# A change to a kernel

A Trainium2 kernel in raw Bass. Each change is traced through the code before it is run; then its result is given, and at the end why.

## The inputs

From the reference program:

~~~python
kernel_name = 'mk_macaron_d1_jaxref_r8_993668'
_drawn_inputs = setup_inputs
def setup_inputs(seed: int=0):
    np.random.seed(seed)
    _w = jnp.asarray
    def _L0_attn_setup():
        import jax, jax.numpy as jnp
        import numpy as np
        BASE_FREQUENCY = 10000.0
        LRP = 17
        MIN_L = 1.0 - LRP / 100.0
        SDT_L = (BASE_FREQUENCY - MIN_L * BASE_FREQUENCY) * 2.0
        ARM_ATTENTION = 2.0
        HEADS_DIM = 64
        def _nrope(xs, base, angle_range):
            N, T, d = xs.shape
            half = d // 2
            inv_freq = base ** (-jnp.arange(half, dtype=jnp.float32) / half)
            pos = jnp.arange(T, dtype=jnp.float32)
            scale = angle_range / jnp.maximum(T - 1, 1)
            ang = pos[:, None] * inv_freq[None, :] * scale
            cos, sin = (jnp.cos(ang), jnp.sin(ang))
            x1, x2 = (xs[..., :half], xs[..., half:])
            return jnp.concatenate([x1 * cos - x2 * sin, x1 * sin + x2 * cos], axis=-1)
        key = jax.random.key(seed)
        ks = jax.random.split(key, 9)
        B, T, E = (4, 128, 128)
        x = jax.random.normal(ks[0], (B, T, E), dtype=jnp.float32)
        def w(k):
            return jax.random.normal(k, (E, E), dtype=jnp.float32) * 0.02
        z = jnp.zeros((E,), dtype=jnp.float32)
        return {'x': x, 'Wq': w(ks[1]), 'bq': z, 'Wk': w(ks[2]), 'bk': z, 'Wv': w(ks[3]), 'bv': z, 'Wo': w(ks[4]), 'bo': z, 'nrope_freq': jnp.zeros((1,), dtype=jnp.float32)}
    _L0_attn_in = _L0_attn_setup()
    def _L0_ffn_setup():
        import jax, jax.numpy as jnp
        import numpy as np
        INT8_MAX = 127.0
        def _absmax_scale(x, axes):
            amax = jnp.max(jnp.abs(x), axis=axes, keepdims=True)
            return jnp.maximum(amax, 1e-12) / INT8_MAX
        key = jax.random.key(seed)
        k1, k2 = jax.random.split(key)
        lhs = jax.random.normal(k1, (4, 1024, 128), dtype=jnp.float32)
        rhs = jax.random.normal(k2, (128, 128), dtype=jnp.float32)
        return {'lhs': lhs, 'rhs': rhs}
    _L0_ffn_in = _L0_ffn_setup()
    _d = {'L0_attn_x': _L0_attn_in['x'], 'L0_attn_Wq': _L0_attn_in['Wq'], 'L0_attn_bq': _L0_attn_in['bq'], 'L0_attn_Wk': _L0_attn_in['Wk'], 'L0_attn_bk': _L0_attn_in['bk'], 'L0_attn_Wv': _L0_attn_in['Wv'], 'L0_attn_bv': _L0_attn_in['bv'], 'L0_attn_Wo': _L0_attn_in['Wo'], 'L0_attn_bo': _L0_attn_in['bo'], 'L0_attn_nrope_freq': _L0_attn_in['nrope_freq'], 'L0_ffn_rhs': _L0_ffn_in['rhs']}
    _x0 = _d['L0_attn_x']
    _d['L0_attn_x'] = jax.random.normal(jax.random.fold_in(jax.random.key(seed), 1), (8, 512, 128), dtype=_x0.dtype)
    del _x0
    return _d
def setup_inputs(seed=0):
    import zlib
    import numpy as np
    out = dict(_drawn_inputs(seed))
    spreads = {'L0_attn_bq': (0.0, 0.8),
     'L0_attn_bk': (0.0, 0.8),
     'L0_attn_bv': (0.0, 0.8),
     'L0_attn_bo': (0.0, 0.469)}
    factors = {'L0_attn_Wq': 8.0, 'L0_attn_Wk': 8.0, 'L0_attn_Wv': 8.0, 'L0_attn_Wo': 8.0}
    for name, (base, spread) in spreads.items():
        noise = np.random.default_rng([zlib.crc32(name.encode()), seed]).standard_normal(out[name].shape)
        drawn = base * np.exp(spread * noise) if base else spread * noise
        out[name] = jnp.asarray(drawn.astype(out[name].dtype))
    for name, factor in factors.items():
        out[name] = (out[name] * factor).astype(out[name].dtype)
    return out
~~~

## The kernel

This version passes the check below. Parts that the changes do not touch are left out, as marked.

~~~python
import concourse.bass as bass
from concourse import mybir
from contextlib import ExitStack
import math
F32 = mybir.dt.float32
F32R = mybir.dt.float32r
BF16 = mybir.dt.bfloat16
ALU = mybir.AluOpType
ACT = mybir.ActivationFunctionType
AX = mybir.AxisListType
BASE_FREQUENCY = 10000.0
MIN_L = 1.0 - 17 / 100.0
SDT_L = (BASE_FREQUENCY - MIN_L * BASE_FREQUENCY) * 2.0
INT8_MAX = 127.0
LN_EPS = 1e-5
ROUND = 1.5 * 2.0 ** 23
PI_BELOW = 3.1415925
def macaron_block(nc, x_d, wq_d, bq_d, wk_d, bk_d, wv_d, bv_d, wo_d, bo_d, freq_d, rhs_d, out_d):
    NB, T, E = x_d.shape
    P = 128
    NT = T // P
    HD = 64
    H = E // HD
    HALF = HD // 4
    SCALE = 1.0 / math.sqrt(HD)
    VW = 96
# ... lines 27 to 30 left out
    with ctx:
        def sb(name, shape, dt=F32):
            return ctx.enter_context(nc.sbuf_tensor(name, shape, dt))
        def pb(name):
            return ctx.enter_context(nc.psum_tensor(name, [P, 512], F32))
        def sem(name):
            return ctx.enter_context(nc.semaphore(name))
        ident = sb("ident", [P, P])
        ident_r = sb("ident_r", [P, P], F32R)
        ident_b = sb("ident_b", [P, P], BF16)
# ... lines 41 to 67 left out
        cos2 = sb("cos2", [P, NT, H, 2, HALF])
        sin2 = sb("sin2", [P, NT, H, 2, HALF])
        half_pow = sb("half_pow", [P, 2 * NT])
        X = sb("X", [P, NB * NT, E])
# ... lines 72 to 82 left out
        f_q = sb("f_q", [P, 2 * NT, E], BF16)
        f_qt = sb("f_qt", [P, 2 * NT, P], BF16)
# ... lines 85 to 90 left out
        a_xn = sb("a_xn", [P, NT, E])
        xnT = sb("xnT", [P, T])
        qk = sb("qk", [P, 2, NT, E])
        rope_c = sb("rope_c", [P, 2, NT * H, 2 * HALF])
        rope_s = sb("rope_s", [P, 2, NT * H, 2, HALF])
        q_hi = sb("q_hi", [P, NT, H, 2, HD], F32R)
        q_lo = sb("q_lo", [P, H, NT, HD + 1], F32R)
        k_hl = sb("k_hl", [P, NT, H, 2, HD], F32R)
        AQ = [sb(f"AQ{h}", [P, T], F32R) for h in range(H)]
        AK = [sb(f"AK{h}", [P, T], F32R) for h in range(H)]
        BQ = [sb(f"BQ{h}", [HD + 1, T], F32R) for h in range(H)]
        BK = [sb(f"BK{h}", [HD + 1, T], F32R) for h in range(H)]
        V = sb("V", [P, NB * NT, H, VW])
        PT = [sb(f"PT{h}", [P, NT, T]) for h in range(H)]
# ... lines 105 to 107 left out
        SM = [pb("SM0"), pb("SM1")]
        ST = [pb("ST0"), pb("ST1")]
        OB = [pb("OB"), ST[0]]
        M0, M1, M2 = pb("M0"), pb("M1"), pb("M2")
        ld_w = sem("ld_w"); ld_w2 = sem("ld_w2"); ld_w3 = sem("ld_w3")
        x_loaded = sem("x_loaded")
        k_pool = sem("k_pool")
        k_dve = sem("k_dve")
# ... lines 116 to 121 left out
        f_q_ok = sem("f_q_ok"); f_qtp = sem("f_qtp"); f_qt_ok = sem("f_qt_ok")
        f_mm_a = sem("f_mm_a"); f_mm_e = sem("f_mm_e")
        f_y_a = sem("f_y_a"); f_y_e = sem("f_y_e")
        x1_ok = sem("x1_ok"); a_stats_ok = sem("a_stats_ok"); a_mv_ok = sem("a_mv_ok"); a_var_ok = sem("a_var_ok")
        a_rstd_ok = sem("a_rstd_ok"); a_shift_ok = sem("a_shift_ok"); a_xn_ok = sem("a_xn_ok")
        a_xnTp = sem("a_xnTp"); xnT_ok = sem("xnT_ok")
        x1c_ok = sem("x1c_ok"); q_ps = sem("q_ps"); k_ps = sem("k_ps"); v_ps = sem("v_ps")
        q_ok = sem("q_ok"); k_ok = sem("k_ok"); v_ok = sem("v_ok")
        rope_m = [sem("rope_mq"), sem("rope_mk")]; rope_ok = [sem("rope_q"), sem("rope_k")]
        qhi_ok = sem("qhi_ok"); qlo_ok = sem("qlo_ok"); khi_ok = sem("khi_ok"); klo_ok = sem("klo_ok")
# ... lines 132 to 135 left out
        bq_ps = [sem(f"bq_ps{h}") for h in range(H)]; bq_ok = [sem(f"bq_ok{h}") for h in range(H)]
# ... lines 137 to 142 left out
        OFFSET = {"A": 3, "L": 2, "B": 1, "C": 0, "D": -1, "E": -2}
        FIRST, LAST = -3, NB + 1
        LOOP = (2, NB - 3)
        K_RHS_QT, K_RHS_SCALE, K_BASE, K_ANGLES, K_TABLES, K_BV, K_C_OUT, K_ONES_ROWS = 8, 10, 13, 15, 17, 18, 19, 20
        def runs(stage, s):
            if not isinstance(s, int):
                return True
            return 0 <= s + OFFSET[stage] < NB
        def steps(eng, step):
            for s in range(0, LOOP[0]):
                step(s)
            with eng.Fori(*LOOP) as s:
                step(s)
            for s in range(LOOP[1], LAST + 1):
                step(s)
        def cnt(stage, s, n=1):
            done = s + OFFSET[stage] + 1
            if isinstance(s, int):
                done = min(max(done, 0), NB)
            return done * n
        def prev(stage, s, n=1):
            return cnt(stage, s - 1, n)
        def rounds(s):
            return s - FIRST + 1
        def after(eng, *users):
            for ran, which, value in users:
                if ran:
                    if not isinstance(value, int) or value > 0:
                        eng.wait_ge(which, value)
                    return
        def apart(eng):
            eng.wait_ge(k_pool, 2)
        def slots(s):
            return (0 if runs("A", s) else NT), (2 * NT if runs("E", s) else NT)
        def tile_of(b, t):
            return X[:, bass.ds(b * NT + t, 1), :]
        def seq(b):
            return X[:, bass.ds(b * NT, NT), :]
        @block.sync
        def _(sp):
            sp.dma_start(rhs_sb[:, :], rhs_d).then_inc(ld_w2, 16)
            sp.dma_start(seq(0).rearrange("p t e -> p (t e)"), x_v[0]).then_inc(x_loaded, 16)
            sp.dma_start(freq[:, :], freq_d.rearrange("(a n) -> a n", a=1).broadcast_to([P, 1])).then_inc(ld_w, 16)
            for i, w in enumerate((wq_d, wk_d, wv_d)):
                sp.dma_start(w_qkv[:, i, :], w).then_inc(ld_w3, 16)
            for i, bias in enumerate((bq_d, bk_d)):
                sp.dma_start(b_qk[:, i, :], bias.rearrange("(a n) -> a n", a=1).broadcast_to([P, E])).then_inc(ld_w3, 16)
            sp.dma_start(w_o[:, :], wo_d).then_inc(ld_w3, 16)
            sp.dma_start(bv_col[:, :], bv_d.rearrange("(n a) -> n a", a=1)).then_inc(ld_w3, 16)
            sp.dma_start(bo_row[:, :], bo_d.rearrange("(a n) -> a n", a=1).broadcast_to([P, E])).then_inc(ld_w3, 16)
            for b in range(1, NB):
                sp.wait_ge(x_loaded, 16 * b)
                sp.dma_start(seq(b).rearrange("p t e -> p (t e)"), x_v[b]).then_inc(x_loaded, 16)
            def step(s):
                if runs("B", s):
                    for h in range(H):
                        sp.wait_ge(ak_ok[h], cnt("B", s))
                        after(sp, (True, st_ps[h], cnt("C", s, NT)))
                        sp.dma_start(BK[h][0:HD, :].bitcast(F32), AK[h][0:HD, :].bitcast(F32)).then_inc(bk_ok[h], 16)
                if runs("E", s):
                    sp.wait_ge(res_ok, cnt("E", s))
                    dst = out_v[bass.ds(s - 2, 1)].rearrange("b p n -> (b p) n")
                    sp.dma_start(dst, seq(s - 2).rearrange("p t e -> p (t e)")).then_inc(stored, 16)
            step(-1)
            steps(sp, step)
            sp.wait_ge(stored, 16 * NB)
        @block.gpsimd
        def _(pool):
            g = nc.gpsimd
            g.memset(ident[:, :], 0.0).then_inc(k_pool, 1)
            pool.wait_ge(k_pool, 1)
            g.affine_select(out=ident[:, :], in_=ident[:, :], compare_op=ALU.not_equal, fill=1.0,
                            base=0, pattern=[[-1, P]], channel_multiplier=1).then_inc(k_pool, 1)
            g.iota(pos[:, :, :], pattern=[[1, NT], [0, HALF]], base=0, channel_multiplier=NT,
                   allow_small_or_imprecise_dtypes=True).then_inc(k_pool, 1)
            g.iota(expo[:, :], pattern=[[-1, HALF]], base=0, channel_multiplier=0,
                   allow_small_or_imprecise_dtypes=True).then_inc(k_pool, 1)
            g.memset(half_pow[:, :], -0.5).then_inc(k_pool, 1)
            def layernorm_rstd(rstd, var, n0, n1, var_ok, rstd_ok, xn_ok, count):
                pool.wait_ge(var_ok, count)
                after(pool, (True, xn_ok, count - 1))
                g.tensor_tensor(rstd[:, n0:n1], var[:, n0:n1], half_pow[:, n0:n1], ALU.pow).then_inc(rstd_ok, 1)
            def rstd_a(s):
                layernorm_rstd(f_rstd, f_var, 0, NT, fa_var_ok, fa_rstd_ok, f_xn_a, cnt("A", s))
            def rstd_l(s):
                layernorm_rstd(a_rstd, a_var, 0, NT, a_var_ok, a_rstd_ok, a_xn_ok, cnt("L", s))
            def rstd_e(s):
                layernorm_rstd(f_rstd, f_var, NT, 2 * NT, fe_var_ok, fe_rstd_ok, f_xn_e, cnt("D", s))
            def add_c_out(s):
                pool.wait_ge(a_xn_ok, cnt("B", s))
                if isinstance(s, int) and s == -1:
                    pool.wait_ge(k_dve, K_C_OUT)
                g.tensor_tensor(seq(s + 1), seq(s + 1), c_out[:, :].unsqueeze(1).broadcast_to([P, NT, E]),
                                ALU.add).then_inc(x1c_ok, 1)
            def rotate_and_split(s):
                for i, (ready, m_ok, r_ok) in enumerate(((q_ok, rope_m[0], rope_ok[0]), (k_ok, rope_m[1], rope_ok[1]))):
                    v = qk[:, i, :, :].rearrange("p t (h s c) -> p (t h) s c", h=H, s=2)[:, :, 1, :]
                    v2 = v.rearrange("p n (s c) -> p n s c", s=2)
                    sin_v = sin2[:, :, :, :, :].rearrange("p t h s c -> p (t h) s c")
                    pool.wait_ge(ready, cnt("B", s))
                    if isinstance(s, int) and s == -1 and i == 0:
                        pool.wait_ge(k_dve, K_TABLES)
                    g.tensor_tensor(rope_c[:, i], v, cos2[:, :, :, :, :].rearrange("p t h s c -> p (t h) (s c)"), ALU.mult).then_inc(m_ok, 1)
                    for j in range(2):
                        g.tensor_tensor(rope_s[:, i, :, j, :], v2[:, :, 1 - j, :], sin_v[:, :, j, :], ALU.mult).then_inc(m_ok, 1)
                    pool.wait_ge(m_ok, cnt("B", s, 3))
                    g.tensor_tensor(v, rope_c[:, i], rope_s[:, i].rearrange("p n s c -> p n (s c)"), ALU.add).then_inc(r_ok, 1)
                q_v = qk[:, 0, :, :].rearrange("p t (h d) -> p t h d", h=H)
                k_v = qk[:, 1, :, :].rearrange("p t (h d) -> p t h d", h=H)
                pool.wait_ge(qhi_ok, cnt("B", s))
                if isinstance(s, int) and s == -1:
                    pool.wait_ge(k_pool, 7)
                after(pool, (True, bq_ps[1], cnt("C", s)))
                g.tensor_tensor(q_lo[:, :, :, 0:HD].rearrange("p h t d -> p t h d"), q_v,
                                q_hi[:, :, :, 0, :].bitcast(F32), ALU.subtract).then_inc(qlo_ok, 1)
                pool.wait_ge(khi_ok, cnt("B", s))
                g.tensor_tensor(k_hl[:, :, :, 1, :], k_v, k_hl[:, :, :, 0, :].bitcast(F32), ALU.subtract).then_inc(klo_ok, 1)
            def add_a(s):
                pool.wait_ge(f_y_a, cnt("A", s))
                g.tensor_tensor(seq(s + 3), f_y[:, 0:NT, :], seq(s + 3), ALU.add).then_inc(x1_ok, 1)
            def add_e(s):
                pool.wait_ge(f_y_e, cnt("E", s))
                g.tensor_tensor(seq(s - 2), f_y[:, NT:2 * NT, :], seq(s - 2), ALU.add).then_inc(res_ok, 1)
            def step(s):
                if runs("B", s):
                    add_c_out(s)
                if runs("A", s):
                    rstd_a(s)
                if runs("B", s):
                    rotate_and_split(s)
                if runs("L", s):
                    rstd_l(s)
                if runs("D", s):
                    rstd_e(s)
                if runs("E", s):
                    add_e(s)
                if runs("A", s):
                    add_a(s)
            pool.wait_ge(k_pool, 5)
            rstd_a(-3)
            pool.wait_ge(k_dve, K_BASE)
            g.tensor_tensor(inv_freq[:, :], base[:, 3:4].broadcast_to([P, HALF]), expo[:, :], ALU.pow).then_inc(k_pool, 1)
            rstd_a(-2)
            g.memset(q_lo[:, :, :, :].bitcast(F32), 0.0).then_inc(k_pool, 1)
            g.memset(V[:, :, :, HD:VW], 1.0).then_inc(k_pool, 1)
            add_a(-3)
            rstd_l(-2)
            rstd_a(-1)
            add_a(-2)
            rstd_l(-1)
            rotate_and_split(-1)
            add_c_out(-1)
            add_a(-1)
            steps(pool, step)
        @block.scalar
        def _(act):
            a = nc.scalar
            act.wait_ge(ld_w, 16)
            a.activation(base[:, 0:1], freq[:, :], ACT.Exp, scale=-1.0).then_inc(k_act, 1)
            def exponentials(s, h, kts):
                for kt in kts:
                    act.wait_ge(st_ps[h], prev("C", s, NT) + kt + 1)
                    if kt == 0:
                        after(act, (True, pv_ps[h], prev("C", s)))
                    a.activation(PT[h][:, kt, :], ST[kt % 2][:, :], ACT.Exp, scale=SCALE).then_inc(exp_ok[h], 1)
            def q_low(s, h):
                act.wait_ge(bq_ps[h], cnt("C", s))
                after(act, (True, st_ps[h], prev("C", s, NT)))
                a.activation(BQ[h][:, :], (M2, M0)[h][0:HD + 1, :], ACT.Copy).then_inc(bq_ok[h], 1)
            def q_operand(s, h):
                act.wait_ge(aq_ps[h], cnt("B", s))
                a.activation(AQ[h][:, :], SM[0][:, :], ACT.Copy).then_inc(aq_ok[h], 1)
            def k_operand(s, h):
                act.wait_ge(ak_ps[h], cnt("B", s))
                after(act, (True, bk_ok[h], prev("B", s, 16)))
                a.activation(AK[h][:, :], SM[1][:, :], ACT.Copy).then_inc(ak_ok[h], 1)
# ... lines 319 to 325 left out
            def rows_a(s):
                normal_rows(s + 3, f_xn, f_shift, f_rstd, 0, fa_shift_ok, f_xn_a, cnt("A", s), (f_xs_ok, rounds(s) - 1))
            def rows_l(s):
                normal_rows(s + 2, a_xn, a_shift, a_rstd, 0, a_shift_ok, a_xn_ok, cnt("L", s), (a_xnTp, prev("L", s)))
            def rows_e(s):
                normal_rows(s - 1, f_xn, f_shift, f_rstd, NT, fe_shift_ok, f_xn_e, cnt("D", s), (f_xs_ok, rounds(s)))
            def copy_xnT(s):
                act.wait_ge(a_xnTp, cnt("B", s))
                after(act, (True, v_ps, prev("B", s)))
                a.activation(xnT[:, :], M1[:, :], ACT.Copy).then_inc(xnT_ok, 1)
            def q_high(s):
                act.wait_ge(rope_ok[0], cnt("B", s))
                after(act, (True, aq_ps[1], prev("B", s)))
                a.activation(q_hi[:, :, :, :, :].rearrange("p t h s d -> p (t h) s d"),
                             qk[:, 0, :, :].rearrange("p t (h d) -> p (t h) d", h=H).unsqueeze(2).broadcast_to([P, NT * H, 2, HD]),
                             ACT.Copy).then_inc(qhi_ok, 1)
            def k_high(s):
                act.wait_ge(rope_ok[1], cnt("B", s))
                after(act, (True, ak_ps[1], prev("B", s)))
                a.activation(k_hl[:, :, :, 0, :], qk[:, 1, :, :].rearrange("p t (h d) -> p t h d", h=H), ACT.Copy).then_inc(khi_ok, 1)
            def copy_f_qt(s):
                lo, hi = slots(s)
                act.wait_ge(f_qtp, rounds(s))
                a.activation(f_qt[:, lo:hi, :], M1[:, :].bitcast(BF16)[:, lo * P:hi * P].rearrange("p (t n) -> p t n", n=P),
                             ACT.Copy).then_inc(f_qt_ok, 1)
            def copy_v(s):
                act.wait_ge(v_ps, cnt("B", s))
                a.activation(V[:, bass.ds((s + 1) * NT, NT), :, 0:HD], M0[:, :].rearrange("p (t h d) -> p t h d", t=NT, h=H),
                             ACT.Copy).then_inc(v_ok, 1)
            def step(s):
                if runs("B", s):
                    copy_xnT(s)
                if runs("D", s):
                    act.wait_ge(oT_ps, cnt("D", s))
                    after(act, (True, y_ps, prev("D", s)))
                    a.activation(oT[:, :], M2[:, :], ACT.Copy).then_inc(oT_ok, 1)
                if runs("C", s):
                    q_low(s, 0)
                    exponentials(s, 0, range(NT))
                if runs("A", s):
                    rows_a(s)
                if runs("B", s):
                    q_high(s)
                if runs("C", s):
                    q_low(s, 1)
                if runs("B", s):
                    k_high(s)
                if runs("C", s):
                    exponentials(s, 1, range(NT))
                copy_f_qt(s)
                if runs("B", s):
                    q_operand(s, 0)
                    copy_v(s)
                    k_operand(s, 0)
                    q_operand(s, 1)
                    k_operand(s, 1)
                if runs("L", s):
                    rows_l(s)
                if runs("D", s):
                    rows_e(s)
            rows_a(-3)
            copy_f_qt(-3)
            rows_a(-2)
            act.wait_ge(k_dve, K_ANGLES)
            a.activation(sines[:, :, :, :], half_angle[:, :, :, :], ACT.Sin).then_inc(k_act, 1)
            a.activation(exp_early[:, :], freq[:, :], ACT.Exp)
            copy_f_qt(-2)
            rows_l(-2)
            copy_xnT(-1)
            rows_a(-1)
            rows_l(-1)
            q_high(-1)
            k_high(-1)
            copy_f_qt(-1)
            q_operand(-1, 0)
            k_operand(-1, 0)
            q_operand(-1, 1)
            k_operand(-1, 1)
            copy_v(-1)
            steps(act, step)
        @block.vector
        def _(dve):
            v = nc.vector
            n = [0]
            def const(ins):
                n[0] += 1
                ins.then_inc(k_dve, 1)
                dve.wait_ge(k_dve, n[0])
            def base_frequency():
                dve.wait_ge(k_act, 1)
                dve.wait_ge(k_pool, 4)
                const(v.tensor_scalar(base[:, 1:2], base[:, 0:1], 1.0, None, ALU.add))
                v.tensor_scalar(expo[:, :], expo[:, :], 1.0 / HALF, None, ALU.mult)
                const(v.reciprocal(base[:, 2:3], base[:, 1:2]))
                const(v.tensor_scalar(base[:, 3:4], base[:, 2:3], SDT_L, MIN_L * BASE_FREQUENCY, ALU.mult, ALU.add))
            def rotary_angles():
                dve.wait_ge(k_pool, 6)
                const(v.tensor_tensor(angle[:, :, :], pos[:, :, :], inv_freq[:, :].unsqueeze(1).broadcast_to([P, NT, HALF]), ALU.mult))
                v.tensor_scalar(half_angle[:, 0], angle[:, :, :], math.pi / (T - 1), PI_BELOW, ALU.mult, ALU.min)
                const(v.tensor_scalar(half_angle[:, 1], angle[:, :, :], -math.pi / (T - 1), math.pi / 2, ALU.mult, ALU.add))
# ... lines 426 to 434 left out
            def ffn_weight_back():
                dve.wait_ge(k_pe, 2)
                const(v.tensor_copy(rhs_q[:, :], M1[:, 0:E // 2].bitcast(BF16)))
                dve.wait_ge(k_pe, 3)
                const(v.tensor_copy(rhs_scale[:, :], M2[:, 0:E]))
# ... lines 440 to 448 left out
            def attention_constants():
                for h in range(H):
                    last = v.memset(BK[h][HD:HD + 1, :].bitcast(F32), 1.0)
                const(last)
            def output_constant():
                dve.wait_ge(ld_w3, 16 * 8)
                v.tensor_copy(ident_r[:, :], ident[:, :])
                const(v.tensor_scalar(bv_mat[:, :], ones[:, :], bv_col[:, 0:1], None, ALU.mult))
            def output_constant_done():
                dve.wait_ge(k_pe, 4)
                const(v.tensor_tensor(c_out[:, :], M0[:, 0:E], bo_row[:, :], ALU.add))
            def row_max(s, h, qts):
                for qt in qts:
                    dve.wait_ge(sm_ps[h], prev("C", s, NT) + qt + 1)
                    v.tensor_reduce(q_lo[:, h, qt, HD:HD + 1], SM[qt % 2][:, :], AX.X, ALU.max, negate=True).then_inc(max_ok[h], 1)
            def normalise(s, h, stage):
                ob = OB[h][:, 0:NT * VW].rearrange("p (t c) -> p t c", c=VW)
                dve.wait_ge(pv_ps[h], cnt(stage, s))
                v.reciprocal(rsum[:, h, :], ob[:, :, HD]).then_inc(rsum_ok[h], 1)
                dve.wait_ge(rsum_ok[h], cnt(stage, s))
                after(dve, (True, oT_ps, prev(stage, s)))
                v.tensor_tensor(o_tok[:, :, h, :], ob[:, :, 0:HD], rsum[:, h, :].unsqueeze(2).broadcast_to([P, NT, HD]),
                                ALU.mult).then_inc(o_ok[h], 1)
            A_STATS = (fa_stats_ok, fa_mv_ok, fa_var_ok)
            L_STATS = (a_stats_ok, a_mv_ok, a_var_ok)
            E_STATS = (fe_stats_ok, fe_mv_ok, fe_var_ok)
            def statistics(b, st, mv, var, o, oks, count):
# ... lines 476 to 484 left out
                dve.wait_ge(mv_ok, count)
                v.tensor_scalar(var[:, o:o + NT], mv[:, o:o + NT, 1], LN_EPS, None, ALU.add).then_inc(var_ok, 1)
            def shift(sh, mv, rstd, o, rstd_ok, shift_ok, xn_ok, count):
                dve.wait_ge(rstd_ok, count)
                after(dve, (True, xn_ok, count - 1))
                v.scalar_tensor_tensor(sh[:, o:o + NT], mv[:, o:o + NT, 0], -1.0, rstd[:, o:o + NT], ALU.mult, ALU.mult).then_inc(shift_ok, 1)
            def stats_a(s):
                apart(dve)
                dve.wait_ge(x_loaded, cnt("A", s, 16))
                after(dve, (True, fa_shift_ok, prev("A", s)))
                statistics(s + 3, f_stats, f_mv, f_var, 0, A_STATS, cnt("A", s))
            def stats_l(s):
                apart(dve)
                dve.wait_ge(x1_ok, cnt("L", s))
                after(dve, (True, a_shift_ok, prev("L", s)))
                statistics(s + 2, a_stats, a_mv, a_var, 0, L_STATS, cnt("L", s))
            def stats_e(s):
                apart(dve)
                dve.wait_ge(x2_ok, cnt("D", s))
                after(dve, (True, fe_shift_ok, prev("D", s)))
                statistics(s - 1, f_stats, f_mv, f_var, NT, E_STATS, cnt("D", s))
            def shift_a(s):
                shift(f_shift, f_mv, f_rstd, 0, fa_rstd_ok, fa_shift_ok, f_xn_a, cnt("A", s))
            def shift_l(s):
                shift(a_shift, a_mv, a_rstd, 0, a_rstd_ok, a_shift_ok, a_xn_ok, cnt("L", s))
            def shift_e(s):
                shift(f_shift, f_mv, f_rstd, NT, fe_rstd_ok, fe_shift_ok, f_xn_e, cnt("D", s))
            def add_biases(s):
                for i, (ps, bank, ok) in enumerate(((q_ps, M0, q_ok), (k_ps, M1, k_ok))):
                    dve.wait_ge(ps, cnt("B", s))
                    after(dve, (True, (qlo_ok, klo_ok)[i], prev("B", s)))
                    if isinstance(s, int) and s == -1:
                        dve.wait_ge(ld_w3, 16 * 8)
                    v.tensor_tensor(qk[:, i, :, :], bank[:, :].rearrange("p (t e) -> p t e", t=NT),
                                    b_qk[:, i, :].unsqueeze(1).broadcast_to([P, NT, E]), ALU.add).then_inc(ok, 1)
            def quantise(s):
                lo, hi = slots(s)
                halves = [0] * runs("A", s) + [NT] * runs("E", s)
                for stage, ok in (("A", f_xn_a), ("E", f_xn_e)):
                    if runs(stage, s):
                        dve.wait_ge(ok, cnt(stage, s))
                v.tensor_reduce(f_amax[:, lo:hi], f_xn[:, lo:hi, :], AX.X, ALU.max, apply_absolute_value=True).then_inc(f_amax_ok, 1)
                dve.wait_ge(f_amax_ok, rounds(s))
                v.tensor_scalar(f_scale[:, lo:hi], f_amax[:, lo:hi], 1e-12, 1.0 / INT8_MAX, ALU.max, ALU.mult).then_inc(f_scale_ok, 1)
                dve.wait_ge(f_scale_ok, rounds(s))
                v.reciprocal(f_inv[:, lo:hi], f_scale[:, lo:hi]).then_inc(f_inv_ok, 1)
                v.tensor_scalar(f_half[:, lo:hi], f_scale[:, lo:hi], 0.5, None, ALU.mult).then_inc(f_half_ok, 1)
                dve.wait_ge(f_inv_ok, rounds(s))
                for o in halves:
                    last = v.tensor_tensor(f_xs[:, o:o + NT, :], f_xn[:, o:o + NT, :],
                                           f_inv[:, o:o + NT].unsqueeze(2).broadcast_to([P, NT, E]), ALU.mult)
                last.then_inc(f_xs_ok, 1)
                dve.wait_ge(f_xs_ok, rounds(s))
                after(dve, (True, f_qtp, rounds(s) - 1))
                v.tensor_scalar(f_q[:, lo:hi, :], f_xs[:, lo:hi, :], ROUND, -ROUND, ALU.add, ALU.add).then_inc(f_q_ok, 1)
            def dequantise(s, o, mm, bank, ok):
                dve.wait_ge(*mm)
# ... lines 542 to 546 left out
            def dequantise_a(s):
                dequantise(s, 0, (f_mm_a, cnt("A", s)), M2, f_y_a)
            def dequantise_e(s):
                dequantise(s, NT, (f_mm_e, cnt("E", s)), M1, f_y_e)
            def step(s):
                if runs("C", s):
                    row_max(s, 0, (0,))
                if runs("D", s):
                    normalise(s, 1, "D")
                if runs("C", s):
                    row_max(s, 0, (1, 2, 3))
                if runs("A", s):
                    stats_a(s)
                if runs("B", s):
                    add_biases(s)
                if runs("C", s):
                    row_max(s, 1, (0, 1))
                if runs("A", s):
                    shift_a(s)
                if runs("C", s):
                    row_max(s, 1, (2, 3))
                quantise(s)
                if runs("C", s):
                    normalise(s, 0, "C")
                if runs("D", s):
                    dve.wait_ge(y_ps, cnt("D", s))
                    dve.wait_ge(x1c_ok, cnt("D", s))
                    v.tensor_tensor(seq(s - 1), M2[:, :].rearrange("p (t e) -> p t e", t=NT), seq(s - 1), ALU.add).then_inc(x2_ok, 1)
                if runs("L", s):
                    stats_l(s)
                if runs("D", s):
                    stats_e(s)
                if runs("L", s):
                    shift_l(s)
                if runs("A", s):
                    dequantise_a(s)
                if runs("D", s):
                    shift_e(s)
                if runs("E", s):
                    dequantise_e(s)
            dve.wait_ge(k_pool, 2)
            const(v.tensor_copy(ident_b[:, :], ident[:, :]))
            const(v.memset(ones[:, :], 1.0))
# ... lines 590 to 599 left out
            quantise(-2)
            stats_l(-2)
            rotary_tables()
            shift_l(-2)
            output_constant()
            stats_a(-1)
            dequantise_a(-2)
            shift_a(-1)
            output_constant_done()
            attention_constants()
            stats_l(-1)
            shift_l(-1)
            add_biases(-1)
            quantise(-1)
            dequantise_a(-1)
            steps(dve, step)
        @block.tensor
        def _(pe):
            t_ = nc.tensor
            pe.wait_ge(k_pool, 2)
            pe.wait_ge(ld_w2, 16)
            t_.transpose(M0[:, 0:E], rhs_sb[:, :], ident[:, :]).then_inc(k_pe, 1)
            pe.wait_ge(k_dve, K_RHS_QT)
            t_.transpose(M1[:, 0:E // 2].bitcast(BF16), rhs_qt[:, :], ident_b[:, :]).then_inc(k_pe, 1)
            t_.matmul(M2[:, 0:E], ones[:, :], rhs_diag[:, :], start=True, stop=True).then_inc(k_pe, 1)
            def output_constant():
                pe.wait_ge(k_dve, K_BV)
                pe.wait_ge(ld_w3, 16 * 8)
                t_.matmul(M0[:, 0:E], bv_mat[:, :], w_o[:, :], start=True, stop=True).then_inc(k_pe, 1)
            def score_for_max(s, h, qt):
                if qt == 0:
                    pe.wait_ge(aq_ok[h], cnt("C", s))
                    pe.wait_ge(ak_ok[h], cnt("C", s))
                if qt < 2 and h == 0:
                    pe.wait_ge(ak_ok[1], cnt("C", s))
                if qt >= 2:
                    pe.wait_ge(max_ok[h], prev("C", s, NT) + qt - 1)
                elif h:
                    pe.wait_ge(max_ok[0], prev("C", s, NT) + qt + 3)
                t_.matmul(SM[qt % 2][:, :], AQ[h][:, qt * P:(qt + 1) * P], AK[h][:, :], start=True, stop=True).then_inc(sm_ps[h], 1)
            def q_low(s, h):
                pe.wait_ge(max_ok[h], cnt("C", s, NT))
                if h == 0:
                    after(pe, (runs("D", s), oT_ok, cnt("D", s)), (runs("A", s - 1), f_y_a, prev("A", s)))
                else:
                    after(pe, (runs("B", s), q_ok, cnt("B", s)), (True, v_ok, cnt("C", s)))
                for qt in range(NT):
                    last = t_.transpose((M2, M0)[h][0:HD + 1, qt * P:(qt + 1) * P].bitcast(F32R), q_lo[:, h, qt, :], ident_r[:, :])
                last.then_inc(bq_ps[h], 1)
            def scores(s, h, kts):
                if kts[0] == 0:
                    pe.wait_ge(bq_ok[h], cnt("C", s))
                    pe.wait_ge(bk_ok[h], cnt("C", s, 16))
                    if isinstance(s, int) and s == 0:
                        pe.wait_ge(k_pool, 8)
                        pe.wait_ge(k_dve, K_ONES_ROWS)
                for kt in kts:
                    if kt >= 2:
                        pe.wait_ge(exp_ok[h], prev("C", s, NT) + kt - 1)
                    elif h:
                        pe.wait_ge(exp_ok[0], prev("C", s, NT) + kt + 3)
                    elif kt == 0:
                        after(pe, (True, exp_ok[1], prev("C", s, NT)))
                        after(pe, (True, o_ok[1], prev("C", s)))
                    t_.matmul(ST[kt % 2][:, :], AK[h][:, kt * P:(kt + 1) * P], AQ[h][:, :], start=True, stop=False)
                    t_.matmul(ST[kt % 2][:, :], BK[h][:, kt * P:(kt + 1) * P], BQ[h][:, :], start=False, stop=True).then_inc(st_ps[h], 1)
            def values(s, h, qt):
                b = s
                if qt == 0:
                    pe.wait_ge(exp_ok[h], cnt("C", s, NT))
                    if h == 0:
                        pe.wait_ge(v_ok, cnt("C", s))
                        after(pe, (True, o_ok[0], prev("C", s)))
                for kt in range(NT):
                    last = t_.matmul(OB[h][:, qt * VW:(qt + 1) * VW], PT[h][:, kt, qt * P:(qt + 1) * P], V[:, bass.ds(b * NT + kt, 1), h, :].rearrange("p t c -> p (t c)"),
                                     start=(kt == 0), stop=(kt == NT - 1))
                if qt == NT - 1:
                    last.then_inc(pv_ps[h], 1)
            def project(i, bank, ok):
                for t in range(NT):
                    last = t_.matmul(bank[:, t * E:(t + 1) * E], xnT[:, t * P:(t + 1) * P], w_qkv[:, i, :], start=True, stop=True)
                last.then_inc(ok, 1)
            def q_operand(s, h):
                pe.wait_ge(qhi_ok, cnt("B", s))
                if h == 0:
                    after(pe, (True, max_ok[1], cnt("C", s, NT)))
                else:
                    pe.wait_ge(aq_ok[0], cnt("B", s))
                for t in range(NT):
                    last = t_.transpose(SM[0][:, t * P:(t + 1) * P].bitcast(F32R),
                                        q_hi[:, t, h, :, :].rearrange("p s d -> p (s d)"), ident_r[:, :])
                last.then_inc(aq_ps[h], 1)
            def k_operand(s, h):
                pe.wait_ge(klo_ok, cnt("B", s))
                if h:
                    pe.wait_ge(ak_ok[0], cnt("B", s))
                for t in range(NT):
                    last = t_.transpose(SM[1][:, t * P:(t + 1) * P].bitcast(F32R),
                                        k_hl[:, t, h, :, :].rearrange("p s d -> p (s d)"), ident_r[:, :])
                last.then_inc(ak_ps[h], 1)
            def step(s):
                first = isinstance(s, int) and s == FIRST
                B, C, D = runs("B", s), runs("C", s), runs("D", s)
                lo, hi = slots(s)
                if C:
                    score_for_max(s, 0, 0)
                    score_for_max(s, 0, 1)
                if D:
                    values(s - 1, 1, 3)
                if B:
                    pe.wait_ge(a_xn_ok, cnt("B", s))
                    after(pe, (runs("E", s - 1), f_y_e, prev("E", s)), (True, f_qt_ok, rounds(s) - 1))
                    for t in range(NT):
                        last = t_.transpose(M1[:, t * P:(t + 1) * P], a_xn[:, t, :], ident[:, :])
                    last.then_inc(a_xnTp, 1)
                if C:
                    score_for_max(s, 0, 2)
                if D:
                    pe.wait_ge(o_ok[0], cnt("D", s))
                    pe.wait_ge(o_ok[1], cnt("D", s))
                    after(pe, (runs("A", s - 1), f_y_a, prev("A", s)), (True, x2_ok, prev("D", s)))
                    for t in range(NT):
                        last = t_.transpose(M2[:, t * P:(t + 1) * P], o_tok[:, t, :, :].rearrange("p h d -> p (h d)"), ident[:, :])
                    last.then_inc(oT_ps, 1)
                if C:
                    score_for_max(s, 0, 3)
                if B:
                    pe.wait_ge(xnT_ok, cnt("B", s))
                    if isinstance(s, int) and s == -1:
                        pe.wait_ge(ld_w3, 16 * 8)
                        pe.wait_ge(k_dve, K_C_OUT)
                    after(pe, (True, v_ok, prev("B", s)))
                    project(0, M0, q_ps)
                if C:
                    q_low(s, 0)
                if B:
                    project(1, M1, k_ps)
                if C:
                    scores(s, 0, (0, 1))
                    score_for_max(s, 1, 0)
                    score_for_max(s, 1, 1)
                    scores(s, 0, (2, 3))
# ... lines 742 to 751 left out
                    values(s, 0, 1)
                    q_low(s, 1)
                    values(s, 0, 2)
                    values(s, 0, 3)
                    scores(s, 1, (0, 1))
                if B:
                    q_operand(s, 0)
                if C:
                    scores(s, 1, (2, 3))
                if first:
                    pe.wait_ge(k_dve, K_RHS_SCALE)
                pe.wait_ge(f_q_ok, rounds(s))
                after(pe, (B, k_ok, cnt("B", s)), (runs("E", s - 1), f_y_e, prev("E", s)))
                for t in range(lo, hi):
                    last = t_.transpose(M1[:, :].bitcast(BF16)[:, t * P:(t + 1) * P], f_q[:, t, :], ident_b[:, :])
                last.then_inc(f_qtp, 1)
                if B:
                    after(pe, (C, bq_ok[1], cnt("C", s)), (True, q_ok, cnt("B", s)))
                    project(2, M0, v_ps)
                    k_operand(s, 0)
                if C:
                    values(s, 1, 0)
                pe.wait_ge(f_qt_ok, rounds(s))
                if runs("A", s):
                    after(pe, (D, x2_ok, cnt("D", s)), (C, bq_ok[0], cnt("C", s)), (True, f_y_a, prev("A", s)))
                    for t in range(NT):
                        last = t_.matmul(M2[:, t * E:(t + 1) * E], f_qt[:, t, :], rhs_q[:, :], start=True, stop=True)
                    last.then_inc(f_mm_a, 1)
                if runs("E", s):
                    for t in range(NT):
                        last = t_.matmul(M1[:, t * E:(t + 1) * E], f_qt[:, NT + t, :], rhs_q[:, :], start=True, stop=True)
                    last.then_inc(f_mm_e, 1)
                if B:
                    q_operand(s, 1)
                if C:
                    values(s, 1, 1)
                if B:
                    k_operand(s, 1)
                if C:
                    values(s, 1, 2)
                if isinstance(s, int) and s == -2:
                    output_constant()
            for s in range(FIRST, 0):
                step(s)
            steps(pe, step)
_INS = ["L0_attn_x", "L0_attn_Wq", "L0_attn_bq", "L0_attn_Wk", "L0_attn_bk", "L0_attn_Wv", "L0_attn_bv",
        "L0_attn_Wo", "L0_attn_bo", "L0_attn_nrope_freq", "L0_ffn_rhs"]
def kernel(**inputs):
    import numpy as _np
    import concourse.bacc as _bacc
    from concourse import mybir as _mybir
    from concourse.bass_utils import run_bass_kernel_spmd as _run
    nc = _bacc.Bacc("TRN2", target_bir_lowering=False, num_devices=1)
    arrays, args = {}, []
    for name in _INS:
        a = _np.ascontiguousarray(inputs[name])
        arrays[f"in_{name}"] = a
        args.append(nc.dram_tensor(f"in_{name}", a.shape, _mybir.dt.from_np(a.dtype), kind="ExternalInput").ap())
    shape = inputs["L0_attn_x"].shape
    out = nc.dram_tensor("out", shape, _mybir.dt.float32, kind="ExternalOutput").ap()
# ... lines 812 to 814 left out
~~~

## The check

Each version is built for the chip and then run in the instruction-level simulator with its race detector on. The run must end, and the outputs must be finite and agree with the reference within bounds. A version can fail by a data race, a semaphore race, a deadlock, NaN or inf, wrong values, a read of memory that it has not written, or a refusal by the build. The simulator fills memory that was never written with NaN and refuses most reads of bytes that still belong to an earlier tile.

## Change 1, to the kernel above

~~~diff
--- before.py
+++ after.py
@@ -206,6 +206,31 @@
             step(-1)
             steps(sp, step)
             sp.wait_ge(stored, 16 * NB)
+        def rotate(eng, g, s, i):
+            m_ok = rope_m[i]
+            v = qk[:, i, :, :].rearrange("p t (h s c) -> p (t h) s c", h=H, s=2)[:, :, 1, :]
+            v2 = v.rearrange("p n (s c) -> p n s c", s=2)
+            sin_v = sin2[:, :, :, :, :].rearrange("p t h s c -> p (t h) s c")
+            eng.wait_ge((q_ok, k_ok)[i], cnt("B", s))
+            if isinstance(s, int) and s == -1:
+                eng.wait_ge(k_dve, K_TABLES)
+            g.tensor_tensor(rope_c[:, i], v, cos2[:, :, :, :, :].rearrange("p t h s c -> p (t h) (s c)"), ALU.mult).then_inc(m_ok, 1)
+            for j in range(2):
+                g.tensor_tensor(rope_s[:, i, :, j, :], v2[:, :, 1 - j, :], sin_v[:, :, j, :], ALU.mult).then_inc(m_ok, 1)
+            eng.wait_ge(m_ok, cnt("B", s, 3))
+            g.tensor_tensor(v, rope_c[:, i], rope_s[:, i].rearrange("p n s c -> p n (s c)"), ALU.add).then_inc(rope_ok[i], 1)
+        def low_part(eng, g, s, i):
+            src = qk[:, i, :, :].rearrange("p t (h d) -> p t h d", h=H)
+            if i == 0:
+                eng.wait_ge(qhi_ok, cnt("B", s))
+                if isinstance(s, int) and s == -1:
+                    eng.wait_ge(k_pool, 7)
+                after(eng, (True, bq_ps[1], cnt("C", s)))
+                g.tensor_tensor(q_lo[:, :, :, 0:HD].rearrange("p h t d -> p t h d"), src,
+                                q_hi[:, :, :, 0, :].bitcast(F32), ALU.subtract).then_inc(qlo_ok, 1)
+            else:
+                eng.wait_ge(khi_ok, cnt("B", s))
+                g.tensor_tensor(k_hl[:, :, :, 1, :], src, k_hl[:, :, :, 0, :].bitcast(F32), ALU.subtract).then_inc(klo_ok, 1)
         @block.gpsimd
         def _(pool):
             g = nc.gpsimd
@@ -234,29 +259,6 @@
                     pool.wait_ge(k_dve, K_C_OUT)
                 g.tensor_tensor(seq(s + 1), seq(s + 1), c_out[:, :].unsqueeze(1).broadcast_to([P, NT, E]),
                                 ALU.add).then_inc(x1c_ok, 1)
-            def rotate_and_split(s):
-                for i, (ready, m_ok, r_ok) in enumerate(((q_ok, rope_m[0], rope_ok[0]), (k_ok, rope_m[1], rope_ok[1]))):
-                    v = qk[:, i, :, :].rearrange("p t (h s c) -> p (t h) s c", h=H, s=2)[:, :, 1, :]
-                    v2 = v.rearrange("p n (s c) -> p n s c", s=2)
-                    sin_v = sin2[:, :, :, :, :].rearrange("p t h s c -> p (t h) s c")
-                    pool.wait_ge(ready, cnt("B", s))
-                    if isinstance(s, int) and s == -1 and i == 0:
-                        pool.wait_ge(k_dve, K_TABLES)
-                    g.tensor_tensor(rope_c[:, i], v, cos2[:, :, :, :, :].rearrange("p t h s c -> p (t h) (s c)"), ALU.mult).then_inc(m_ok, 1)
-                    for j in range(2):
-                        g.tensor_tensor(rope_s[:, i, :, j, :], v2[:, :, 1 - j, :], sin_v[:, :, j, :], ALU.mult).then_inc(m_ok, 1)
-                    pool.wait_ge(m_ok, cnt("B", s, 3))
-                    g.tensor_tensor(v, rope_c[:, i], rope_s[:, i].rearrange("p n s c -> p n (s c)"), ALU.add).then_inc(r_ok, 1)
-                q_v = qk[:, 0, :, :].rearrange("p t (h d) -> p t h d", h=H)
-                k_v = qk[:, 1, :, :].rearrange("p t (h d) -> p t h d", h=H)
-                pool.wait_ge(qhi_ok, cnt("B", s))
-                if isinstance(s, int) and s == -1:
-                    pool.wait_ge(k_pool, 7)
-                after(pool, (True, bq_ps[1], cnt("C", s)))
-                g.tensor_tensor(q_lo[:, :, :, 0:HD].rearrange("p h t d -> p t h d"), q_v,
-                                q_hi[:, :, :, 0, :].bitcast(F32), ALU.subtract).then_inc(qlo_ok, 1)
-                pool.wait_ge(khi_ok, cnt("B", s))
-                g.tensor_tensor(k_hl[:, :, :, 1, :], k_v, k_hl[:, :, :, 0, :].bitcast(F32), ALU.subtract).then_inc(klo_ok, 1)
             def add_a(s):
                 pool.wait_ge(f_y_a, cnt("A", s))
                 g.tensor_tensor(seq(s + 3), f_y[:, 0:NT, :], seq(s + 3), ALU.add).then_inc(x1_ok, 1)
@@ -269,7 +271,10 @@
                 if runs("A", s):
                     rstd_a(s)
                 if runs("B", s):
-                    rotate_and_split(s)
+                    rotate(pool, g, s, 0)
+                    rotate(pool, g, s, 1)
+                    low_part(pool, g, s, 0)
+                    low_part(pool, g, s, 1)
                 if runs("L", s):
                     rstd_l(s)
                 if runs("D", s):
@@ -290,7 +295,8 @@
             rstd_a(-1)
             add_a(-2)
             rstd_l(-1)
-            rotate_and_split(-1)
+            rotate(pool, g, -1, 0)
+            low_part(pool, g, -1, 0)
             add_c_out(-1)
             add_a(-1)
             steps(pool, step)
@@ -393,15 +399,15 @@
             rows_l(-2)
             copy_xnT(-1)
             rows_a(-1)
-            rows_l(-1)
             q_high(-1)
             k_high(-1)
-            copy_f_qt(-1)
             q_operand(-1, 0)
             k_operand(-1, 0)
             q_operand(-1, 1)
             k_operand(-1, 1)
+            copy_f_qt(-1)
             copy_v(-1)
+            rows_l(-1)
             steps(act, step)
         @block.vector
         def _(dve):
@@ -606,11 +612,13 @@
             dequantise_a(-2)
             shift_a(-1)
             output_constant_done()
+            stats_l(-1)
+            add_biases(-1)
+            rotate(dve, v, -1, 1)
+            shift_l(-1)
+            low_part(dve, v, -1, 1)
+            quantise(-1)
             attention_constants()
-            stats_l(-1)
-            shift_l(-1)
-            add_biases(-1)
-            quantise(-1)
             dequantise_a(-1)
             steps(dve, step)
         @block.tensor
@@ -697,21 +705,49 @@
                     last = t_.transpose(SM[1][:, t * P:(t + 1) * P].bitcast(F32R),
                                         k_hl[:, t, h, :, :].rearrange("p s d -> p (s d)"), ident_r[:, :])
                 last.then_inc(ak_ps[h], 1)
+            def transpose_xn(s):
+                pe.wait_ge(a_xn_ok, cnt("B", s))
+                after(pe, (runs("E", s - 1), f_y_e, prev("E", s)), (True, f_qt_ok, rounds(s) - 1))
+                for t in range(NT):
+                    last = t_.transpose(M1[:, t * P:(t + 1) * P], a_xn[:, t, :], ident[:, :])
+                last.then_inc(a_xnTp, 1)
+            def project_q(s):
+                pe.wait_ge(xnT_ok, cnt("B", s))
+                if isinstance(s, int) and s == -1:
+                    pe.wait_ge(ld_w3, 16 * 8)
+                    pe.wait_ge(k_dve, K_C_OUT)
+                after(pe, (True, v_ok, prev("B", s)))
+                project(0, M0, q_ps)
+            def project_v(s):
+                after(pe, (runs("C", s), bq_ok[1], cnt("C", s)), (True, q_ok, cnt("B", s)))
+                project(2, M0, v_ps)
+            def ffn_transpose(s):
+                lo, hi = slots(s)
+                pe.wait_ge(f_q_ok, rounds(s))
+                after(pe, (runs("B", s), k_ok, cnt("B", s)), (runs("E", s - 1), f_y_e, prev("E", s)))
+                for t in range(lo, hi):
+                    last = t_.transpose(M1[:, :].bitcast(BF16)[:, t * P:(t + 1) * P], f_q[:, t, :], ident_b[:, :])
+                last.then_inc(f_qtp, 1)
+            def ffn_product_a(s):
+                pe.wait_ge(f_qt_ok, rounds(s))
+                after(pe, (runs("D", s), x2_ok, cnt("D", s)), (runs("C", s), bq_ok[0], cnt("C", s)), (True, f_y_a, prev("A", s)))
+                for t in range(NT):
+                    last = t_.matmul(M2[:, t * E:(t + 1) * E], f_qt[:, t, :], rhs_q[:, :], start=True, stop=True)
+                last.then_inc(f_mm_a, 1)
+            def ffn_product_e(s):
+                pe.wait_ge(f_qt_ok, rounds(s))
+                for t in range(NT):
+                    last = t_.matmul(M1[:, t * E:(t + 1) * E], f_qt[:, NT + t, :], rhs_q[:, :], start=True, stop=True)
+                last.then_inc(f_mm_e, 1)
             def step(s):
-                first = isinstance(s, int) and s == FIRST
-                B, C, D = runs("B", s), runs("C", s), runs("D", s)
-                lo, hi = slots(s)
+                A, B, C, D, E_ = (runs(stage, s) for stage in "ABCDE")
                 if C:
                     score_for_max(s, 0, 0)
                     score_for_max(s, 0, 1)
                 if D:
                     values(s - 1, 1, 3)
                 if B:
-                    pe.wait_ge(a_xn_ok, cnt("B", s))
-                    after(pe, (runs("E", s - 1), f_y_e, prev("E", s)), (True, f_qt_ok, rounds(s) - 1))
-                    for t in range(NT):
-                        last = t_.transpose(M1[:, t * P:(t + 1) * P], a_xn[:, t, :], ident[:, :])
-                    last.then_inc(a_xnTp, 1)
+                    transpose_xn(s)
                 if C:
                     score_for_max(s, 0, 2)
                 if D:
@@ -724,12 +760,7 @@
                 if C:
                     score_for_max(s, 0, 3)
                 if B:
-                    pe.wait_ge(xnT_ok, cnt("B", s))
-                    if isinstance(s, int) and s == -1:
-                        pe.wait_ge(ld_w3, 16 * 8)
-                        pe.wait_ge(k_dve, K_C_OUT)
-                    after(pe, (True, v_ok, prev("B", s)))
-                    project(0, M0, q_ps)
+                    project_q(s)
                 if C:
                     q_low(s, 0)
                 if B:
@@ -758,29 +789,16 @@
                     q_operand(s, 0)
                 if C:
                     scores(s, 1, (2, 3))
-                if first:
-                    pe.wait_ge(k_dve, K_RHS_SCALE)
-                pe.wait_ge(f_q_ok, rounds(s))
-                after(pe, (B, k_ok, cnt("B", s)), (runs("E", s - 1), f_y_e, prev("E", s)))
-                for t in range(lo, hi):
-                    last = t_.transpose(M1[:, :].bitcast(BF16)[:, t * P:(t + 1) * P], f_q[:, t, :], ident_b[:, :])
-                last.then_inc(f_qtp, 1)
+                ffn_transpose(s)
                 if B:
-                    after(pe, (C, bq_ok[1], cnt("C", s)), (True, q_ok, cnt("B", s)))
-                    project(2, M0, v_ps)
+                    project_v(s)
                     k_operand(s, 0)
                 if C:
                     values(s, 1, 0)
-                pe.wait_ge(f_qt_ok, rounds(s))
-                if runs("A", s):
-                    after(pe, (D, x2_ok, cnt("D", s)), (C, bq_ok[0], cnt("C", s)), (True, f_y_a, prev("A", s)))
-                    for t in range(NT):
-                        last = t_.matmul(M2[:, t * E:(t + 1) * E], f_qt[:, t, :], rhs_q[:, :], start=True, stop=True)
-                    last.then_inc(f_mm_a, 1)
-                if runs("E", s):
-                    for t in range(NT):
-                        last = t_.matmul(M1[:, t * E:(t + 1) * E], f_qt[:, NT + t, :], rhs_q[:, :], start=True, stop=True)
-                    last.then_inc(f_mm_e, 1)
+                if A:
+                    ffn_product_a(s)
+                if E_:
+                    ffn_product_e(s)
                 if B:
                     q_operand(s, 1)
                 if C:
@@ -789,10 +807,22 @@
                     k_operand(s, 1)
                 if C:
                     values(s, 1, 2)
-                if isinstance(s, int) and s == -2:
-                    output_constant()
-            for s in range(FIRST, 0):
-                step(s)
+            pe.wait_ge(k_dve, K_RHS_SCALE)
+            ffn_transpose(-3)
+            ffn_product_a(-3)
+            ffn_transpose(-2)
+            ffn_product_a(-2)
+            output_constant()
+            transpose_xn(-1)
+            project_q(-1)
+            project(1, M1, k_ps)
+            q_operand(-1, 0)
+            k_operand(-1, 0)
+            q_operand(-1, 1)
+            k_operand(-1, 1)
+            ffn_transpose(-1)
+            project_v(-1)
+            ffn_product_a(-1)
             steps(pe, step)
 _INS = ["L0_attn_x", "L0_attn_Wq", "L0_attn_bq", "L0_attn_Wk", "L0_attn_bk", "L0_attn_Wv", "L0_attn_bv",
         "L0_attn_Wo", "L0_attn_bo", "L0_attn_nrope_freq", "L0_ffn_rhs"]
~~~

### Trace

1. The diff in order.
- New shared `rotate(eng, g, s, i)` and `low_part(eng, g, s, i)`, using qk, rope_c, rope_s, q_lo, k_hl and rope_m, rope_ok, qlo_ok, klo_ok.
- `rotate_and_split` goes. Pool `step` makes four calls; the Pool prologue keeps only i=0.
- ACT prologue: `copy_f_qt(-1)` moves after the k operands, `rows_l(-1)` to the end.
- DVE prologue: `stats_l`, `add_biases`, `rotate(..., 1)`, `shift_l`, `low_part(..., 1)`, `quantise`, then `attention_constants`.
- PE: five helper functions hold what stood inline; `step` calls them.
- PE prologue: `step(-3..-1)` becomes an explicit list, with all operand transposes (SM0, SM1) ahead of `ffn_transpose(-1)` (M1) and `project_v(-1)` (M0).

2. The helpers against the removed inline code. `transpose_xn`, `project_q`, `project_v` and `ffn_transpose` keep every wait. The `f_qt_ok` wait was unconditional and now sits in both products. With NB=8, A runs for s ≤ 4 and E for s ≥ 2, so each s from 0 to 9 keeps at least one. K_RHS_SCALE=10 is waited for before `ffn_transpose(-3)`. `first`, `lo` and `hi` vanish from `step`; part of `step` is left out, and no printed remaining line uses them. `E_` does not shadow the size `E`.

3. Does the PE list lose a call of step(-1)? At s=-1, runs("C") is false (-1) and runs("D") is false (-2). The printed B pieces were the a_xn transposes, projections 0, 1 and 2, two q operands and two k operands. All appear, plus the transpose and A product. At s=-2 the list has a transpose, a product and `output_constant()`. The count agrees.

4. M1 by hand. `ffn_transpose(-2)` follows `ffn_product_a(-3)`, which waited f_qt_ok ≥ 1, so ACT has read the bank. `transpose_xn(-1)` waits f_qt_ok ≥ rounds(-1)-1 = 2. Projection 1 follows xnT_ok ≥ 1, waited for in `project_q`. `ffn_transpose(-1)` waits k_ok ≥ 1, so DVE has read the k bank. In step 0, `transpose_xn(0)` waits f_qt_ok ≥ 3. Every reuse of M1 has its semaphore.

5. M0, M2 and SM. `output_constant` writes M0, and `project_q(-1)` waits K_C_OUT=19, after the DVE read. `project_v(-1)` waits q_ok ≥ 1; `project_q(0)` waits v_ok ≥ 1. `ffn_product_a(-1)` on M2 waits f_y_a ≥ 2, and `q_low(0,0)` waits f_y_a ≥ 3. SM0 is reused by q_operand h=1 after aq_ok[0] ≥ 1, SM1 after ak_ok[0] ≥ 1. `score_for_max(0,0,0)` waits ak_ok[1] ≥ 1, which ACT issues after AQ1 in its FIFO; the Trainium skill's PSUM page calls the ScalarE queue strict FIFO. The bank collision described there has no unguarded pair here.

6. Can DVE rotation read unfinished data? `rotate(dve, v, -1, 1)` waits k_ok ≥ 1, although the producer is DVE itself, and k_dve ≥ 17 for the tables. The Trainium skill's VectorE page warns that the drain alone does not protect a same-engine read-after-write; this explicit wait does. The three products raise rope_m[1] to 3, and the sum waits for 3 before it overwrites qk[:, 1]. `rotary_tables` is partly left out, but the K_TABLES threshold it must meet is printed.

7. Is `low_part` on DVE ordered after the sum? It waits khi_ok ≥ 1. ACT's `k_high(-1)` raises that after rope_ok[1] ≥ 1, which the sum raises. Both k_hl[..., 0, :] and the rotated qk are complete. PE reads k_hl only after klo_ok ≥ 1. Operands are SBUF, fp32 inputs with an F32R output, all starting at partition 0: legal for VectorE, with no quadrant mismatch.

8. Do Pool and DVE collide in rotation? Pool uses qk[:, 0], rope_c[:, 0], rope_s[:, 0]; DVE uses index 1. Only cos2 and sin2 are shared, as reads. At s=0 Pool takes index 1 after k_ok ≥ 2. That follows DVE's `low_part`, and `add_biases(0)` additionally waits klo_ok ≥ 1. So the buffers change owner in order.

9. Semaphores now raised by two engines. rope_m[1]: DVE makes 1 to 3 and waits for 3; Pool makes 4 to 6 only after k_ok ≥ 2. Pool's target of 6 is cnt("B", 0, 3). rope_ok[1]: DVE's increment is seen by ACT before khi_ok, hence before DVE reaches add_biases(0). klo_ok: Pool's second increment needs khi_ok ≥ 2, and `k_high(0)` waits ak_ps[1] ≥ 1, after PE's klo_ok ≥ 1. No early increment can satisfy another's wait.

10. Deadlock walk. DVE reaches c_out through PE's `output_constant`, which needs f_y_a ≥ 1 and f_qt_ok ≥ 2, both earlier. `stats_l(-1)` needs x1_ok ≥ 2 from Pool `add_a(-2)`, fed by dequantise_a(-2). `shift_l(-1)` needs a_rstd_ok ≥ 2; Pool's `rstd_l(-1)` precedes `rotate` there and needs only a_var_ok 2 and a_xn_ok 1. DVE then waits khi_ok; ACT first needs rows_a(-1) (fa_shift_ok 3, already raised) and q_high(-1) (rope_ok[0], Pool). Pool's rotation needs only q_ok and tables. No cycle through DVE.

11. The second half of that walk. ACT handles q0, k0, q1, k1 in PE's order; k0 needs klo_ok, which DVE supplies before quantise(-1). `quantise(-1)` needs f_xn_a ≥ 3 and f_qtp ≥ 2, both earlier. PE then does transpose, V, product; ACT does copy_f_qt, copy_v, rows_l. The product needs f_qt_ok 3, which ACT supplies without waiting on V. `add_a(-1)` gets f_y_a 3 from dequantise_a(-1). All four queues enter step 0.

12. Is late `rows_l(-1)` awaited too soon? It raises a_xn_ok to 2. Consumers of 2 are `transpose_xn(0)`, `add_c_out(0)` and the step-0 rstd and shift; all lie after ACT's supplying instructions. Its overwrite of a_xn waits a_xnTp ≥ 1 through the passed pair (normal_rows is partly left out). Its shift and rstd cannot be rewritten before a_xn_ok ≥ 2.

13. Constant count: `attention_constants` is still the const after `output_constant_done`, hence 20. PE waits K_ONES_ROWS before first using row 64 of BK; sync's DMA writes rows 0 to 63 only.

14. Weighing. No fault met. The riskiest new access is DVE's work on qk[:, 1] and k_hl, with semaphores shared with Pool; `eng.wait_ge(khi_ok, cnt("B", s))` and Pool's k_ok ≥ 2 close it. Some doubt remains only in left-out lines. The forecast is a pass.

Verdict before the run: it passes the check (chance of passing: 87 in 100).

### Result

The version failed with a data race.

~~~text
RaceCondition: Single-core race (core 0)
READ(q_lo) without proper synchronization with prior op WRITE(q_lo) which is Pool instruction #25, but this READ is only synchronized with Pool instructions through #24.
Prior Instruction I-194 :  PL TensorTensor wait:S[k_pool]>=7 out=[dt.float32r@q_lo_set:[[520, 128], [65, 4], [260, 2], [1, 64]]] in=[dt.float32@qk_set:[[1024, 128], [1, 512]], dt.float32@q_hi_set:[[1024, 128], [128, 8], [1, 64]]] op=AluOpType.subtract  update:S[qlo_ok]++1
Current Instruction I-1984 :  PE Matmult wait:S[f_y_a]>=3 out=[dt.float32r@M2_set:[[512, 65], [1, 128]]] in=[dt.float32r@ident_r_set:[[128, 128], [1, 128]], dt.float32r@q_lo_set:[[520, 128], [1, 65]]] start_tensor_calc=True stop_tensor_calc=True is_transpose=True tile_size=(128, 128) tile_position=(0, 0) 
~~~

## Trying a fix

The message's write, I-194, is Pool's `low_part(pool, g, -1, 0)`, with its k_pool ≥ 7 wait. The read, I-1984, is a PE transpose of `q_low(0, 0)`, after f_y_a ≥ 3. Nothing there waits for qlo_ok. Before the change, Pool subtracted q and then k, so the klo_ok ≥ 1 in PE's `k_operand(-1, 0)` also covered q_lo. `low_part(dve, v, -1, 1)` now raises that count on DVE; rope_ok[0], raised by Pool's preceding sum, reaches PE only through Pool #24. PE must have qlo_ok ≥ 1 before the h=0 transposes. A wait in `q_low` keeps the operand transposes early and names the producer. The h=1 call follows in PE's queue and also has q_ok ≥ 2, behind DVE's qlo_ok wait. Later steps keep Pool's klo_ok.

~~~diff
--- before.py
+++ after.py
@@ -649,4 +649,5 @@
                 pe.wait_ge(max_ok[h], cnt("C", s, NT))
                 if h == 0:
+                    pe.wait_ge(qlo_ok, cnt("C", s))
                     after(pe, (runs("D", s), oT_ok, cnt("D", s)), (runs("A", s - 1), f_y_a, prev("A", s)))
                 else:
~~~

At s=0 the new wait asks for qlo_ok ≥ 1, which Pool #25 itself raises. In later steps it asks for s+1, already supplied before the klo_ok that PE waited for. Pool's next qlo_ok increment needs bq_ps[1], raised by PE after this wait, so no early count or deadlock arises. The q_lo memset stays ordered before the row maxima through rope_ok[0]. A second lost ordering in left-out lines remains the main risk. Chance of passing: 88 in 100.

The patched version passed the check.

The pass confirms that the missing edge was Pool's `qlo_ok` and that no second fault showed; the patched version was not run on a chip. The patch cures the fault. It gives up no part of the change: at s = 0 the added wait asks only for the write of `q_lo` that the transposes read, and from s = 1 on the wait repeats an order that Pool's `klo_ok` already gives. The printed code shows no other place to mend.

## Why change 1 failed

The deciding rule, that engines are ordered only by semaphores, is in the Trainium skill's architecture page, which calls unsynchronised access to the same memory a real hazard. Before the change the edge was borrowed: `klo_ok`, awaited for `k_hl`, came from the same engine's later instruction. In change 1 the first `klo_ok` comes from DVE and orders nothing after Pool's write, so a chip could read stale `q_lo`; the failing version was not run on one.

The trace in hindsight. Step 5 names `q_low(0,0)`, the reader of `q_lo`, but only for its bank M2; no step asks what orders its read of `q_lo`. Step 7 treats the moved `low_part` only from the k side: "PE reads k_hl only after klo_ok". It takes `klo_ok` as guarding `k_hl` alone.

Step 8, "So the buffers change owner in order", covers index 1 only, and step 14's "No fault met" rests on that gap. Step 14 is also wrong that doubt remains "only in left-out lines": the missing edge lies in printed lines. Step 1 miscounts: the diff adds six PE helper functions, not five; this has no part in the race.

The printed code shows it. In the failing version `qlo_ok` is awaited only in `add_biases`. On DVE, step 0 issues `row_max(s, 0, (1, 2, 3))` before `add_biases(s)`, so `max_ok[0]` = 4 says nothing about `qlo_ok`. `f_y_a` ≥ 3 belongs to the still earlier `dequantise_a(-1)`. Following these waits, and PE's earlier ones, back to Pool leads no further than the sum before `low_part`, so no edge reaches Pool's write of `q_lo`.

The M1 hand-overs of step 4, the semaphore counts of step 9 and the deadlock walk of steps 10 and 11 hold on recount.

To carry over. When an instruction that raises a semaphore moves to another engine, list every earlier read or write on its old engine that waiters on that semaphore were relying on. Check that another chain of waits still orders each one before the access that conflicts with it, and add a wait where none does, as for `q_lo`, which had been covered by `klo_ok`.
